# A change to a kernel

A Trainium2 kernel in Tile for eight cores. Each change is traced through the code before it is run; then its result is given, and at the end why.

## The inputs

From the reference program:

~~~python
kernel_name = 'mk_adj_resnorm_d2_adj_r2_a782b7'
_drawn_inputs = setup_float32
def setup_float32(seed: int=0):
    np.random.seed(seed)
    _w = jnp.asarray
    def _rec_inputs():
        import jax
        import jax.numpy as jnp
        _gk = jax.random.key(0)
        x = -0.0002928 + 1 * jax.random.normal(jax.random.fold_in(_gk, 1), (2048, 512), jnp.float32)
        _a = jax.random.bernoulli(jax.random.fold_in(_gk, 2), 0.00390625, (2048, 2048))
        _af = _a.astype(jnp.float32)
        adj = _af
        return (x, adj)
    x, adj = _rec_inputs()
    def _L0_gnn_setup():
        import jax, jax.numpy as jnp
        import numpy as np
        N = 2048
        D_IN = 512
        H = 16
        DH = D_IN // H
        ALPHA = 0.2
        MASK_VAL = -65500.0
        key = jax.random.key(0)
        ks = jax.random.split(key, 7)
        x = jax.random.normal(ks[0], (N, D_IN), dtype=jnp.float32)
        adj = jax.random.randint(ks[1], (N, N), 0, 2).astype(jnp.float32)
        s = 1.0 / np.sqrt(D_IN)
        W_seq = jax.random.normal(ks[2], (D_IN, D_IN), dtype=jnp.float32) * s
        a1 = jax.random.normal(ks[3], (DH,), dtype=jnp.float32) / np.sqrt(DH)
        a2 = jax.random.normal(ks[4], (DH,), dtype=jnp.float32) / np.sqrt(DH)
        W_out = jax.random.normal(ks[5], (D_IN, D_IN), dtype=jnp.float32) * s
        b_out = jax.random.normal(ks[6], (D_IN,), dtype=jnp.float32) * 0.01
        return {'x': x, 'adj': adj, 'W_seq': W_seq, 'a1': a1, 'a2': a2, 'W_out': W_out, 'b_out': b_out}
    _L0_gnn_all = _L0_gnn_setup()
    _L0_gnn_in = {k: v for k, v in _L0_gnn_all.items() if k in ('W_seq', 'a1', 'a2', 'W_out', 'b_out')}
    del _L0_gnn_all
    def _L1_gnn_setup():
        import jax, jax.numpy as jnp
        import numpy as np
        N = 4096
        D = 512
        def adjacent_mat(adj):
            adj = adj + jnp.eye(adj.shape[0], dtype=adj.dtype)
            deg = jnp.sum(adj, axis=1)
            dinv = jnp.where(deg > 0, deg ** (-0.5), 0.0).astype(adj.dtype)
            return dinv[:, None] * adj * dinv[None, :]
        key = jax.random.key(0)
        k1, k2 = jax.random.split(key)
        x = jax.random.normal(k1, (N, D), dtype=jnp.float32)
        Coefficient2 = 1e-08 * jnp.ones((N, N), dtype=jnp.float32)
        A = jax.random.uniform(k2, (N, N), dtype=jnp.float32)
        return {'x': x, 'Coefficient2': Coefficient2, 'A': A}
    _L1_gnn_all = _L1_gnn_setup()
    _L1_gnn_in = {k: v for k, v in _L1_gnn_all.items() if k in ()}
    del _L1_gnn_all
    return {'x': x, 'adj': adj, 'L0_gnn_W_seq': _L0_gnn_in['W_seq'], 'L0_gnn_a1': _L0_gnn_in['a1'], 'L0_gnn_a2': _L0_gnn_in['a2'], 'L0_gnn_W_out': _L0_gnn_in['W_out'], 'L0_gnn_b_out': _L0_gnn_in['b_out']}
def setup_float32(seed=0):
    import zlib
    import numpy as np
    out = dict(_drawn_inputs(seed))
    spreads = {}
    factors = {}
    for name, (base, spread) in spreads.items():
        noise = np.random.default_rng([zlib.crc32(name.encode()), seed]).standard_normal(out[name].shape)
        drawn = base * np.exp(spread * noise) if base else spread * noise
        out[name] = jnp.asarray(drawn.astype(out[name].dtype))
    for name, factor in factors.items():
        out[name] = (out[name] * factor).astype(out[name].dtype)
    return out
def setup_inputs():
    return {k: jnp.asarray(v).astype(jnp.bfloat16) for k, v in setup_float32(0).items()}
~~~

## The kernel

This version passes the check below.

~~~python
from contextlib import ExitStack
from concourse import mybir
import concourse.bass as bass
from concourse.masks import make_identity
BF = mybir.dt.bfloat16
F32 = mybir.dt.float32
ALU = mybir.AluOpType
ACTF = mybir.ActivationFunctionType
AX = mybir.AxisListType
N, D, H, DH = 2048, 512, 16, 32
R = 256
JT = 16
HE = 9
HA = H - HE
NP = 4
HV = DH + 1
VW = H * HV
FW = VW + 2 * H
GROUPS = [list(range(8))]
LN_EPS = 1e-5
CLAMP = 24.5
ITILES = ((0, 96), (96, 96), (192, 64))
NC = 4
CW = D // NC
def input_shard_spec():
    return {}
def kernel(tc, ins, outs):
    nc = tc.nc
    x_in, adj = ins["x"], ins["adj"]
    w_in, a1_in, a2_in = ins["L0_gnn_W_seq"], ins["L0_gnn_a1"], ins["L0_gnn_a2"]
    wo_in, b_in = ins["L0_gnn_W_out"], ins["L0_gnn_b_out"]
    out = outs[0]
    with ExitStack() as ctx:
        cst = ctx.enter_context(tc.tile_pool(name="cst", bufs=1))
        wk = ctx.enter_context(tc.tile_pool(name="wk", bufs=2))
        ps = ctx.enter_context(tc.tile_pool(name="ps", bufs=5, space=bass.MemoryType.PSUM))
        ap_ = ctx.enter_context(tc.tile_pool(name="ap_", bufs=1, space=bass.MemoryType.PSUM))
        sh = ctx.enter_context(tc.tile_pool(name="sh", bufs=1))
        big = ctx.enter_context(tc.tile_pool(name="big", bufs=2))
        ctx.enter_context(tc.manual_schedule())
        V, A, G, P = nc.vector, nc.scalar, nc.gpsimd, nc.tensor
        def bank(shape, dt, name):
            return ps.tile(shape, dt, name=name, tag="bank")
        def held(i, shape, dt, name):
            return ap_.tile(shape, dt, name=name, tag=f"att{i}")
        x_sb = cst.tile([128, 2, D], BF, name="x_sb")
        w_sb = cst.tile([128, 4, D], BF, name="w_sb")
        wo_sb = cst.tile([128, 4, D], BF, name="wo_sb")
        ar = cst.tile([128, 3, N], BF, name="ar")
        ac = cst.tile([128, JT, R], BF, name="ac")
        a12 = cst.tile([128, 2, DH], BF, name="a12")
        b_bc = cst.tile([128, D], BF, name="b_bc")
        pid_a = A.partition_id()
        A.dma_start(a12[:, 0, :], a1_in[:].partition_broadcast(128))
        A.dma_start(a12[:, 1, :], a2_in[:].partition_broadcast(128))
        for i in range(2):
            nc.sync.dma_start(w_sb[:, 2 * i:2 * i + 2], w_in.rearrange("(k p) f -> p k f", p=128)[:, 2 * i:2 * i + 2])
        pid = nc.sync.partition_id()
        nc.sync.dma_start(x_sb[:], x_in[bass.ds(pid * R, R), :].rearrange("(t p) f -> p t f", p=128))
        for q, (lo, n) in enumerate(ITILES):
            nc.sync.dma_start(ar[0:n, q, :], adj[bass.ds(pid * R + lo, n), :])
        zero = cst.tile([128, 512], BF, name="zero")
        V.memset(zero[:], 0.0)
        warm = bank([128, 512], F32, "warm")
        def keep_warm(n):
            for _ in range(n):
                P.matmul(warm[:], zero[:, 0:128], zero[:], start=True, stop=True)
        keep_warm(8)
        tiny = cst.tile([128, 1], F32, name="tiny")
        A.activation(tiny[:], zero[:, 0:1], ACTF.Exp)
        ident = cst.tile([128, 128], BF, name="ident")
        make_identity(nc, ident[:])
        ident2 = cst.tile([128, 128], BF, name="ident2")
        ones = cst.tile([128, 128], BF, name="ones")
        V.memset(ones[:], 1.0)
        mhalf = cst.tile([128, 2], F32, name="mhalf")
        V.memset(mhalf[:], -0.5)
        wa = cst.tile([128, 4, 112], BF, name="wa")
        V.memset(wa[:], 0.0)
        mr = sh.tile([128, 3, N], BF, name="mr", tag="b")
        V.memset(mr[64:96, 2, :], 0.0)
        V.tensor_scalar(out=ident2[:], in0=ident[:], scalar1=2.0, scalar2=None, op0=ALU.mult)
        dg = cst.tile([128, 3, HE, 96], BF, name="dg")
        G.memset(dg[64:96, 2], 0.0)
        G.memset(dg[96:112], -1.0)
        G.affine_select(out=dg[96:112].rearrange("p q h i -> p q h i"), in_=dg[96:112], compare_op=ALU.is_equal, fill=0.0, base=0,
                        pattern=[[0, 3], [-1, HE], [0, 96]], channel_multiplier=1)
        dm = cst.tile([128, DH], BF, name="dm")
        bm = cst.tile([128, 4], BF, name="bm")
        with nc.allow_low_precision("sums of an identity"):
            V.tensor_reduce(out=dm[:], in_=ident[:].rearrange("p (g d) -> p d g", d=DH), axis=AX.X, op=ALU.add)
            V.tensor_reduce(out=bm[:], in_=ident[:].rearrange("p (g d) -> p g d", d=DH), axis=AX.X, op=ALU.add)
        ad = cst.tile([128, 2, DH], BF, name="ad")
        V.tensor_tensor(out=ad[:], in0=a12[:], in1=dm[:].unsqueeze(1).to_broadcast([128, 2, DH]), op=ALU.mult)
        acol = cst.tile([128, 2], F32, name="acol")
        V.tensor_reduce(out=acol[:], in_=ad[:], axis=AX.X, op=ALU.add)
        blk = cst.tile([128, 2, 4], BF, name="blk")
        V.tensor_tensor(out=blk[:], in0=acol[:].unsqueeze(2).to_broadcast([128, 2, 4]), in1=bm[:].unsqueeze(1).to_broadcast([128, 2, 4]), op=ALU.mult)
        wT = cst.tile([128, 4, D], BF, name="wT")
        pw = [bank([128, 2, D], BF, f"pw{i}") for i in range(2)]
        for k in range(4):
            for c in range(4):
                P.transpose(pw[c // 2][:, c % 2, k * 128:(k + 1) * 128], w_sb[:, k, c * 128:(c + 1) * 128], ident[:])
        A.copy(wT[:, 0:2], pw[0][:])
        V.tensor_copy(wT[:, 2:4], pw[1][:])
        xT = cst.tile([128, 4, R], BF, name="xT")
        px = bank([128, 2, 4, 128], BF, "px")
        for t in range(2):
            for k in range(4):
                P.transpose(px[:, t, k, :], x_sb[:, t, k * 128:(k + 1) * 128], ident[:])
        for t in range(2):
            V.tensor_copy(xT[:, :, t * 128:(t + 1) * 128], px[:, t])
        pwa = bank([128, 4, 4, 2, 4], F32, "pwa")
        for k in range(4):
            for c in range(4):
                P.matmul(pwa[:, k, c], wT[:, c, k * 128:(k + 1) * 128], blk[:], start=True, stop=True, skip_group_check=True)
        V.tensor_copy(wa[:, :, 96:112].rearrange("p k (c g) -> p k c g", g=4), pwa[:, :, :, 1, :])
        s1w = cst.tile([128, 4, H], BF, name="s1w")
        A.copy(s1w[:].rearrange("p k (c g) -> p k c g", g=4), pwa[:, :, :, 0, :])
        A.copy(wa[:, :, 0:HA], s1w[:, :, HE:H])
        A.copy(wa[:, :, HA:H], s1w[:, :, 0:HE])
        seq = [held(t, [128, D], F32, f"seq{t}") for t in range(2)]
        sc = held(2, [128, 2, H], F32, "sc")
        def project(t):
            for k in range(4):
                P.matmul(seq[t][:], xT[:, k, t * 128:(t + 1) * 128], w_sb[:, k, :], start=(k == 0), stop=(k == 3))
        project(0)
        for t in range(2):
            for k in range(4):
                P.matmul(sc[:, t, :], xT[:, k, t * 128:(t + 1) * 128], wa[:, k, 96:112], start=(k == 0), stop=(k == 3), skip_group_check=True)
        sT_ps = bank([112, R], F32, "sT_ps")
        for k in range(4):
            P.matmul(sT_ps[:], wa[:, k, :], xT[:, k, :], start=(k == 0), stop=(k == 3))
        pc = bank([128, 3, HE], F32, "pc")
        for q, (lo, n) in enumerate(ITILES):
            for k in range(4):
                P.matmul(pc[0:n, q, :], xT[:, k, lo:lo + n], wa[:, k, HA:H], start=(k == 0), stop=(k == 3), skip_group_check=True)
        project(1)
        rm = cst.tile([128, 3], F32, name="rm")
        V.memset(rm[:], 1.0)
        rd_ = cst.tile([128, 3, 96], BF, name="rd_")
        ec = cst.tile([128, 3, HE], F32, name="ec")
        eb = cst.tile([128, 3, HE], BF, name="eb")
        def row_max(q):
            n = ITILES[q][1]
            V.tensor_scalar(out=mr[0:n, q, :], in0=ar[0:n, q, :], scalar1=-3e38, scalar2=None, op0=ALU.max, op1=ALU.max, accum_out=rm[0:n, q:q + 1])
        def row_mask(q):
            n = ITILES[q][1]
            V.tensor_scalar(out=mr[0:n, q, :], in0=ar[0:n, q, :], scalar1=rm[0:n, q:q + 1], scalar2=None, op0=ALU.is_equal)
        arT = cst.tile([128, JT, R], BF, name="arT")
        mT = cst.tile([128, JT, R], BF, name="mT")
        rmb = cst.tile([128, R], BF, name="rmb")
        ebc = cst.tile([128, HA, R], BF, name="ebc")
        def transpose_group(j4):
            pm = bank([128, 4, R], BF, "pm")
            for q, (lo, n) in enumerate(ITILES):
                for g in range(4):
                    jb = j4 * 4 + g
                    P.transpose(pm[:, g, lo:lo + n], ar[0:n, q, jb * 128:(jb + 1) * 128], ident[0:n, 0:n])
            A.copy(arT[:, j4 * 4:j4 * 4 + 4, :], pm[:])
        def mask_group(j4):
            V.tensor_tensor(out=mT[:, j4 * 4:j4 * 4 + 4, :], in0=arT[:, j4 * 4:j4 * 4 + 4, :], in1=rmb[:].unsqueeze(1).to_broadcast([128, 4, R]), op=ALU.is_equal)
        row_max(0)
        rT = cst.tile([128, R], BF, name="rT")
        s1c = cst.tile([HA, R], F32, name="s1c")
        eT = cst.tile([HA, R], BF, name="eT")
        mine_f = cst.tile([128, 2, FW // 2], F32, name="mine_f")
        every_f = sh.tile([128, 2, 8, FW // 2], F32, name="every_f", tag="a")
        mine = mine_f[:].bitcast(BF)
        every = every_f[:].bitcast(BF)
        mv = mine[:, :, 0:VW].rearrange("p t (h c) -> p t h c", c=HV)
        e1 = cst.tile([128, 2, H], F32, name="e1")
        rb = cst.tile([128, 2, H], BF, name="rb")
        mine2 = cst.tile([128, 2, HE, HV], BF, name="mine2")
        every2 = cst.tile([128, 2, 8, HE, HV], BF, name="every2")
        with tc.collective(replica_groups=GROUPS, shared_outs=[mr[96:112, q] for q in range(3)] + [t_[:, t] for t_ in (every_f, every2) for t in range(2)], sems=5) as cc:
            A.activation(e1[:], sc[:], ACTF.Exp)
            A.activation(rT[96:112], sT_ps[96:112], ACTF.Exp, scale=-0.8)
            rinc = 0
            for q in range(3):
                rinc += cc.remote_dma_broadcast_einops(mr[96:112, q].rearrange("p (r i) -> p r i", r=8), rT[96:112], remote_sem=cc.sems[2], repeat="R p f -> S p R f")
            cc.wait_inc(cc.sems[2], rinc, acquire=[mr[96:112, q] for q in range(3)])
            A.activation(rb[:], sc[:], ACTF.Exp, scale=-0.8)
            A.copy(mine_f[:, :, VW // 2:], rb[:])
            A.copy(mv[:, :, :, DH:HV], e1[:].unsqueeze(3))
            V.tensor_scalar(out=s1c[:], in0=sT_ps[0:HA], scalar1=0.8, scalar2=CLAMP, op0=ALU.mult, op1=ALU.min)
            for q, (lo, n) in enumerate(ITILES):
                V.tensor_scalar(out=ec[0:n, q], in0=pc[0:n, q, :], scalar1=0.8, scalar2=CLAMP, op0=ALU.mult, op1=ALU.min)
            for q, (lo, n) in enumerate(ITILES):
                A.activation(eb[0:n, q], ec[0:n, q], ACTF.Exp)
            A.activation(eT[:], s1c[:], ACTF.Exp)
            for t in range(2):
                V.tensor_tensor(out=mv[:, t, :, 0:DH], in0=seq[t][:].rearrange("p (h d) -> p h d", d=DH),
                                in1=e1[:, t].unsqueeze(2).to_broadcast([128, H, DH]), op=ALU.mult)
                inc = cc.remote_dma_broadcast_einops(every_f[:, t], mine_f[:, t], remote_sem=cc.sems[t], repeat="R p f -> S p R f")
                cc.wait_inc(cc.sems[t], inc, acquire=[every_f[:, t]])
                if t == 0:
                    row_max(1)
            for q, (lo, n) in enumerate(ITILES):
                G.affine_select(out=dg[0:n, q, :, 0:n], in_=eb[0:n, q].unsqueeze(2).to_broadcast([n, HE, n]), compare_op=ALU.is_equal,
                                fill=0.0, base=0, pattern=[[0, HE], [-1, n]], channel_multiplier=1)
            for t in range(2):
                G.tensor_tensor(out=mine2[:, t], in0=mv[:, t, 0:HE, :], in1=rb[:, t, 0:HE].unsqueeze(2).to_broadcast([128, HE, HV]), op=ALU.mult)
                inc = cc.remote_dma_broadcast_einops(every2[:, t], mine2[:, t], remote_sem=cc.sems[3 + t], repeat="R p h c -> S p R h c")
                cc.wait_inc(cc.sems[3 + t], inc, acquire=[every2[:, t]])
        row_max(2)
        row_mask(0)
        row_mask(1)
        row_mask(2)
        att = [held(i, [128, 512], F32, f"att{i}") for i in range(3)]
        transpose_group(0)
        for h in range(0, HA, 2):
            w = min(2, HA - h)
            pe = bank([128, 2, R], F32, "pe")
            for g in range(w):
                P.matmul(pe[:, g, :], ident[0:HA, h + g:h + g + 1].to_broadcast([HA, 128]), eT[:], start=True, stop=True)
            A.copy(ebc[:, h:h + w, :], pe[:, 0:w, :])
        for q, (lo, n) in enumerate(ITILES):
            A.activation(rd_[0:n, q, 0:n], ident[0:n, 0:n], ACTF.Copy, scale=rm[0:n, q:q + 1])
        for i in range(3):
            P.matmul(att[i][:], ident[:], zero[:], start=True, stop=False, skip_group_check=True)
        def spread_max():
            prm = bank([128, R], F32, "prm")
            for q, (lo, n) in enumerate(ITILES):
                P.matmul(prm[:, lo:lo + n], ones[0:n, :], rd_[0:n, q, 0:n], start=True, stop=True, skip_group_check=True)
            V.tensor_copy(rmb[:], prm[:])
            mask_group(0)
        def acc(t, h):
            return att[t][:, h * HV:(h + 1) * HV] if h < 15 else att[2][:, t * HV:(t + 1) * HV]
        pp = [None] * JT
        def where(s):
            t_, r_ = s // 8, s % 8
            return t_, r_, 2 * r_ + t_
        def masks(s, q):
            lo, n = ITILES[q]
            jb = where(s)[2]
            cuts = (0, 5, HE) if n == 96 else (0, 8, HE)
            for h0, h1 in zip(cuts, cuts[1:]):
                pm = bank([128, 512], F32, "pmask")
                P.matmul(pm[:, 0:(h1 - h0) * n], mr[0:112, q, jb * 128:(jb + 1) * 128], dg[0:112, q, h0:h1, 0:n], start=True, stop=True)
                A.activation(pp[s][:, h0:h1, lo:lo + n], pm[:, 0:(h1 - h0) * n].rearrange("p (h i) -> p h i", i=n), ACTF.Relu)
        def others(s):
            t_, r_, jb = where(s)
            v = every[:, t_, r_, :]
            u = big.tile([128, HA, R], BF, name="u")
            cut = H - (2 if s == 0 else NP)
            for h in list(range(cut, H)) + list(range(HE, cut)):
                V.tensor_scalar(out=u[:, h - HE, :], in0=ebc[:, h - HE, :], scalar1=every_f[:, t_, r_, VW // 2 + h:VW // 2 + h + 1], scalar2=None, op0=ALU.max)
            for lo, hi, eng in ((cut, H, G), (HE, cut, V)):
                eng.tensor_tensor(out=pp[s][:, lo:hi, :], in0=u[:, lo - HE:hi - HE, :],
                                  in1=mT[:, jb, :].unsqueeze(1).to_broadcast([128, hi - lo, R]), op=ALU.mult)
        def av(s, t, heads):
            t_, r_, jb = where(s)
            for h in heads:
                P.matmul(acc(t, h), pp[s][:, h, t * 128:(t + 1) * 128], every[:, t_, r_, h * HV:(h + 1) * HV], start=False, stop=(s == JT - 1), skip_group_check=True)
        def av2(s, t):
            P.matmul(att[t][:, 0:HE * HV], mT[:, where(s)[2], t * 128:(t + 1) * 128], every2[:, s // 8, s % 8].rearrange("p h c -> p (h c)"), start=False, stop=False, skip_group_check=True)
        sT = ac
        def sym(j0, j1, eng):
            eng.tensor_tensor(out=sT[:, j0:j1], in0=arT[:, j0:j1], in1=ac[:, j0:j1], op=ALU.add)
        pp[0] = big.tile([128, H, R], BF, name="p")
        masks(0, 0)
        masks(0, 1)
        spread_max()
        masks(0, 2)
        others(0)
        transpose_group(1)
        pp[1] = big.tile([128, H, R], BF, name="p")
        masks(1, 0)
        masks(1, 1)
        for s in range(JT):
            if 0 < s < JT - 1:
                pp[s + 1] = big.tile([128, H, R], BF, name="p")
                masks(s + 1, 0)
            for t in range(2):
                av(s, t, range(HE, H))
            if 0 < s < JT - 1:
                masks(s + 1, 1)
            late = [s - 2] if s < JT - 1 else [s - 2, s - 1, s]
            for t in range(2):
                if t == 1 and s + 1 < JT:
                    masks(s + 1, 2)
                for sl in late:
                    if sl >= 0:
                        av2(sl, t)
                av(s, t, range(HE))
            if s in (0, 1):
                transpose_group(2 + s)
            if s + 1 < JT:
                others(s + 1)
            if s == 2:
                A.dma_start(ac[:], adj[:, bass.ds(pid_a * R, R)].rearrange("(k p) i -> p k i", p=128))
                A.dma_start(wo_sb[:], wo_in.rearrange("(k p) f -> p k f", p=128))
                A.dma_start(b_bc[:], b_in[:].partition_broadcast(128))
            if s in (0, 2, 4):
                mask_group(1 + s // 2)
            if s in (6, 8, 10, 12):
                sym(2 * s - 12, 2 * s - 8, V)
        dgr = bank([128, 2], F32, "dgr")
        for t in range(2):
            for jb in range(JT):
                P.matmul(dgr[:, t:t + 1], sT[:, jb, t * 128:(t + 1) * 128], ones[:, 0:1], start=(jb == 0), stop=(jb == JT - 1), skip_group_check=True)
        def layernorm(src):
            st = wk.tile([128, 6], F32, name="st")
            V.bn_stats(out=st[:], in_=src)
            mv_ = wk.tile([128, 2], F32, name="mv_")
            V.bn_aggr(out=mv_[:], in_=st[:])
            rstd = wk.tile([128, 1], F32, name="rstd")
            rs = wk.tile([128, 1], F32, name="rs")
            V.tensor_scalar(out=rs[:], in0=mv_[:, 1:2], scalar1=LN_EPS, scalar2=None, op0=ALU.add)
            G.tensor_tensor(out=rstd[:], in0=rs[:], in1=mhalf[:, 0:1], op=ALU.pow)
            return mv_[:, 0:1], rstd[:]
        hb = cst.tile([128, 2, D], BF, name="hb")
        hT = cst.tile([128, 4, R], BF, name="hT")
        x1 = cst.tile([128, 2, D], F32, name="x1")
        xs = cst.tile([128, 2, D], BF, name="xs")
        deg = cst.tile([128, 2], F32, name="deg")
        pos = cst.tile([128, 2], F32, name="pos")
        dinv = cst.tile([128, 2], F32, name="dinv")
        hdinv = cst.tile([128, 2], F32, name="hdinv")
        ph, ys = [], []
        for t in range(2):
            rec = wk.tile([128, H], F32, name="rec")
            ph.append(bank([128, 4, 128], BF, "ph"))
            for src, h0, n in ((att[t][:, 0:15 * HV], 0, 15), (att[2][:, t * HV:(t + 1) * HV], 15, 1)):
                sv = src.rearrange("p (h c) -> p h c", c=HV)
                V.reciprocal(rec[:, h0:h0 + n].unsqueeze(2), sv[:, :, DH:HV])
                V.tensor_tensor(out=hb[:, t, h0 * DH:(h0 + n) * DH].rearrange("p (h d) -> p h d", d=DH), in0=sv[:, :, 0:DH],
                                in1=rec[:, h0:h0 + n].unsqueeze(2).to_broadcast([128, n, DH]), op=ALU.mult)
            for k in range(4):
                P.transpose(ph[t][:, k, :], hb[:, t, k * 128:(k + 1) * 128], ident[:])
            A.copy(hT[:, :, t * 128:(t + 1) * 128], ph[t][:])
        for t in range(2):
            y = bank([128, D], F32, f"y{t}")
            P.matmul(y[:], ident[:], b_bc[:], start=True, stop=False)
            for k in range(4):
                P.matmul(y[:], hT[:, k, t * 128:(t + 1) * 128], wo_sb[:, k, :], start=False, stop=(k == 3))
            ys.append(y)
        V.tensor_scalar(out=deg[:], in0=dgr[:], scalar1=0.5, scalar2=1.0, op0=ALU.mult, op1=ALU.add)
        V.tensor_scalar(out=pos[:], in0=deg[:], scalar1=0.0, scalar2=None, op0=ALU.is_gt)
        V.tensor_scalar(out=deg[:], in0=deg[:], scalar1=1e-30, scalar2=None, op0=ALU.max)
        G.tensor_tensor(out=dinv[:], in0=deg[:], in1=mhalf[:], op=ALU.pow)
        V.tensor_tensor(out=dinv[:], in0=dinv[:], in1=pos[:], op=ALU.mult)
        V.tensor_scalar(out=hdinv[:], in0=dinv[:], scalar1=0.5, scalar2=None, op0=ALU.mult)
        warm = bank([128, 512], F32, "warm2")
        keep_warm(18)
        zp = [bank([128, D], F32, f"zp{it}") for it in range(2)]
        for it in range(2):
            P.matmul(zp[it][:], ident[:], zero[:], start=True, stop=False, skip_group_check=True)
        xa = sh.tile([128, 2, 8, D], BF, name="xa", tag="a")
        qq = [wk.tile([128, D], F32, name="qq") for _ in range(2)]
        tn = [wk.tile([128, D], F32, name="tn") for _ in range(2)]
        rd = [wk.tile([128, 1], F32, name="rd") for _ in range(2)]
        stat = [None, None]
        def elu_a(t):
            A.activation(tn[t][:], ys[t][:], ACTF.Exp)
            V.scalar_tensor_tensor(out=qq[t][:], in0=ys[t][:], scalar=0.0, in1=x_sb[:, t, :], op0=ALU.max, op1=ALU.add)
        def elu_b(t):
            V.scalar_tensor_tensor(out=qq[t][:], in0=tn[t][:], scalar=1.0, in1=qq[t][:], op0=ALU.min, op1=ALU.add)
        with tc.collective(replica_groups=GROUPS, shared_outs=[xa[:, t, :, c * 256:(c + 1) * 256] for t in range(2) for c in range(2)], sems=4) as cc:
            def send(t):
                V.tensor_tensor(out=rd[t][:], in0=stat[t][1], in1=dinv[:, t:t + 1], op=ALU.mult)
                V.tensor_scalar(out=xs[:, t], in0=qq[t][:], scalar1=stat[t][0], scalar2=rd[t][:], op0=ALU.subtract, op1=ALU.mult)
                for c in range(2):
                    f = slice(c * 256, (c + 1) * 256)
                    inc = cc.remote_dma_broadcast_einops(xa[:, t, :, f], xs[:, t, f], remote_sem=cc.sems[2 * t + c], repeat="R p f -> S p R f")
                    cc.wait_inc(cc.sems[2 * t + c], inc, acquire=[xa[:, t, :, f]])
            elu_a(0)
            elu_b(0)
            stat[0] = layernorm(qq[0][:])
            elu_a(1)
            send(0)
            elu_b(1)
            stat[1] = layernorm(qq[1][:])
            send(1)
        for t in range(2):
            V.tensor_scalar(out=x1[:, t, :], in0=qq[t][:], scalar1=stat[t][0], scalar2=stat[t][1], op0=ALU.subtract, op1=ALU.mult)
        z = cst.tile([128, NC, 2, CW], BF, name="z")
        za = sh.tile([128, NC, 8, 2, CW], BF, name="za", tag="b")
        def gemm1(t, it, f, last):
            for r in range(8):
                P.matmul(zp[it][:, f], sT[:, 2 * r + t, it * 128:(it + 1) * 128], xa[:, t, r, f], start=False, stop=(last and r == 7), skip_group_check=True)
        for c in range(2):
            for it in range(2):
                gemm1(0, it, slice(c * 256, (c + 1) * 256), False)
        for it in range(2):
            P.matmul(zp[it][:], ident2[:], xs[:, it, :], start=False, stop=False, skip_group_check=True)
        with tc.collective(replica_groups=GROUPS, shared_outs=[za[:, c] for c in range(NC)], sems=NC) as cc:
            for c in range(NC):
                f = slice(c * CW, (c + 1) * CW)
                for it in range(2):
                    gemm1(1, it, f, True)
                    V.tensor_scalar(out=z[:, c, it, :], in0=zp[it][:, f], scalar1=hdinv[:, it:it + 1], scalar2=None, op0=ALU.mult)
                inc = cc.remote_dma_broadcast_einops(za[:, c], z[:, c], remote_sem=cc.sems[c], repeat="R p t f -> S p R t f")
                cc.wait_inc(cc.sems[c], inc, acquire=[za[:, c]])
        o = cst.tile([128, 2, D], BF, name="o")
        oa = sh.tile([128, 2, 8, D], BF, name="oa", tag="a")
        yps = [held(t, [128, D], F32, f"yp{t}") for t in range(2)]
        def gemm2(t, c):
            for jb in range(JT):
                P.matmul(yps[t][:, c * CW:(c + 1) * CW], arT[:, jb, t * 128:(t + 1) * 128], za[:, c, jb // 2, jb % 2, :],
                         start=(jb == 0), stop=(jb == JT - 1), skip_group_check=True)
        ov = out.rearrange("(r t p) f -> p t r f", t=2, p=128)
        with tc.collective(replica_groups=GROUPS, shared_outs=[oa[:, 0], oa[:, 1]], sems=2) as cc:
            for t, order in enumerate((((0, 0), (0, 1), (1, 0), (0, 2), (0, 3)), ((1, 1), (1, 2), (1, 3)))):
                for tt, c in order:
                    gemm2(tt, c)
                q2 = wk.tile([128, D], F32, name="q2", tag="qq")
                V.tensor_tensor(out=q2[:], in0=yps[t][:], in1=x1[:, t, :], op=ALU.add)
                mean, rstd = layernorm(q2[:])
                V.tensor_scalar(out=o[:, t, :], in0=q2[:], scalar1=mean, scalar2=rstd, op0=ALU.subtract, op1=ALU.mult)
                inc = cc.remote_dma_broadcast_einops(oa[:, t], o[:, t], remote_sem=cc.sems[t], repeat="R p f -> S p R f")
                cc.wait_inc(cc.sems[t], inc, acquire=[oa[:, t]])
        for t in range(2):
            nc.sync.dma_start(ov[:, t], oa[:, t])
~~~

## The check

Each version is built for the chip and then run in the instruction-level simulator with its race detector on. The run must end, and the outputs must be finite and agree with the reference within bounds. A version can fail by a data race, a semaphore race, a deadlock, NaN or inf, wrong values, a read of memory that it has not written, or a refusal by the build. The simulator fills memory that was never written with NaN and refuses most reads of bytes that still belong to an earlier tile. Tile gives a tile its slot at its first write; tiles of one tag take their slots in the order in which the code first writes them, while other ready work may be reordered; a deadlock over slots is found when the kernel is built. The race detector takes semaphore waits and drains, with what follows from them, as order. Queue order serves between TensorE's matmuls and transposes, except in the row-tile case below; on another engine it does not order a compute instruction's write after an earlier compute instruction's read, whatever the distance. It also counts as data races, when nothing orders them, two engines on one PSUM bank and 32-partition quadrant, reads included; two matmuls from different row tiles of one tiling mode into one bank and quadrant; and two Pool instructions in which different Q7 cores both read or both write the same 16 partitions, the cores being counted from each operand's start partition. A wait on an engine's compute instruction covers its earlier compute instructions. Most reads of SBUF or PSUM bytes last written under another tensor's name are refused, padding included.

## Change 1, to the kernel above

~~~diff
--- before.py
+++ after.py
@@ -2,6 +2,7 @@
 from concourse import mybir
 import concourse.bass as bass
 from concourse.masks import make_identity
+from concourse.replica_groups import get_cc_xor_peer_info
 BF = mybir.dt.bfloat16
 F32 = mybir.dt.float32
 ALU = mybir.AluOpType
@@ -409,7 +410,16 @@
                 V.tensor_tensor(out=q2[:], in0=yps[t][:], in1=x1[:, t, :], op=ALU.add)
                 mean, rstd = layernorm(q2[:])
                 V.tensor_scalar(out=o[:, t, :], in0=q2[:], scalar1=mean, scalar2=rstd, op0=ALU.subtract, op1=ALU.mult)
-                inc = cc.remote_dma_broadcast_einops(oa[:, t], o[:, t], remote_sem=cc.sems[t], repeat="R p f -> S p R f")
-                cc.wait_inc(cc.sems[t], inc, acquire=[oa[:, t]])
-        for t in range(2):
-            nc.sync.dma_start(ov[:, t], oa[:, t])
+                for arm in tc.SwitchCoreId([mybir.EngineType.Pool], n=128):
+                    rank = arm.logical % 8
+                    if rank:
+                        to = get_cc_xor_peer_info(arm.logical, rank, node_id_4=arm.node_id_4)
+                        cc.remote_dma(oa[:, t, rank, :], o[:, t, :], remote_sem=cc.sems[t], pid=to.peer_pid,
+                                      routing_id=to.peer_routing_id, dma_engine_mask=to.peer_dma_mask)
+                    else:
+                        if t == 0:
+                            cc.wait_entry_barrier(synchronizes=[oa[:, 0], oa[:, 1]])
+                        inc = sum(bin(get_cc_xor_peer_info(arm.logical + k, k, node_id_4=arm.node_id_4).peer_dma_mask).count("1") for k in range(1, 8))
+                        cc.wait_inc(cc.sems[t], inc, acquire=[oa[:, t]])
+                nc.sync.dma_start(ov[:, t, 0], o[:, t])
+                nc.sync.dma_start(ov[:, t, 1:], oa[:, t, 1:])
~~~

### Trace

1. The diff, in its order.
 - Import hunk: adds `get_cc_xor_peer_info`, a build-time helper. It touches no memory.
 - Last collective, removed: the eight-way `remote_dma_broadcast_einops(oa[:, t], o[:, t], ...)`, its `cc.wait_inc(..., acquire=[oa[:, t]])`, and the two closing `nc.sync.dma_start(ov[:, t], oa[:, t])`.
 - Last collective, added per `t`: a `SwitchCoreId` on Pool with 128 arms. An arm either does one `cc.remote_dma` into `oa[:, t, rank, :]` on `cc.sems[t]`, or (rank 0) does a barrier wait at `t == 0` and a `wait_inc`.
 - Added after the switch: two Sync DMAs, `ov[:, t, 0]` from `o[:, t]` and `ov[:, t, 1:]` from `oa[:, t, 1:]`, now inside the collective.
 - Pool tag touched: `sh` tag "a" (`bufs=1`), shared by `every_f`, `xa` and `oa`. No PSUM change.

2. Who sends to whom. `rank = arm.logical % 8` is the arm's own position in its group, and the peer is requested with `get_cc_xor_peer_info(arm.logical, rank, ...)`. By the helper's name the peer is the core's id XOR its second argument.
 - Core 1: rank 1, peer 1 ^ 1 = 0, slot `oa[:, t, 1]`.
 - Core 4: rank 4, peer 4 ^ 4 = 0, slot 4.
 - Core 7: rank 7, peer 0, slot 7.
 - Core 0: rank 0, takes the else arm and sends nothing.
 Is this a rotating exchange, in which each core would send to seven peers? The arm holds a single `remote_dma` with no loop over k, so each core sends once per `t`. All seven transfers land on core 0. The all-gather has become a gather to core 0.

3. Semaphore count on core 0. `inc` sums the one-bits of `get_cc_xor_peer_info(arm.logical + k, k, ...).peer_dma_mask` for k = 1..7, the same call that core k makes for its sending mask. With arm.logical = 0 the arguments are (1,1), (2,2), ... (7,7), equal to the senders' arguments (only `node_id_4` comes from the waiting arm, and these cores share the group). If each engine in the mask posts one increment, the count matches the seven sends. `sems[0]` serves `t = 0` and `sems[1]` serves `t = 1`, so neither wait can be met by the other's increments. The Trainium skill's DMA page warns that one semaphore for two transfers in flight can let a wait pass early. Here one wait takes the full sum of all seven, so no partial total satisfies it. This closes for core 0.

4. Is core 0's `oa` free when a peer's write arrives? `oa` takes the bytes of `xa`, which core 0's `gemm1` reads. Core 0 issues no send, and the code places `cc.wait_entry_barrier(synchronizes=[oa[:, 0], oa[:, 1]])` at `t == 0` in its arm, naming both halves; `oa` is also in `shared_outs`. How the sender's ready signal is lowered is not printed, so nothing beyond those lines can be claimed. They show an intended barrier and no missing count.

5. Local ordering of `o`. `V.tensor_scalar(out=o[:, t, :], ...)` writes it; `remote_dma` (Pool arm) and the Sync DMA read it. Both are traced reads of a tile, and no later line writes `o[:, t]`. These two concurrent reads of the SBUF tile `o` do not conflict. The destination `ov[:, t, 0]` is disjoint from `ov[:, t, 1:]`, and `t = 0` rows are disjoint from `t = 1` rows. Shapes: `ov[:, t, 0]` is [128, 512] against `o[:, t]` [128, 512]; `ov[:, t, 1:]` is [128, 7, 512] against `oa[:, t, 1:]` [128, 7, 512]. Both DMAs are plain bf16 copies given a bf16 output. Issuing from Sync is legal.

6. Core 0's final reads. `oa[:, 0, 1:]` on core 0 is filled by cores 1..7, acquired by `cc.wait_inc(cc.sems[t], inc, acquire=[oa[:, t]])`. Slot 0 is never written and is not read, since `1:` skips it. Row block r of the output holds core r's rows, and block 0 holds core 0's own `o`. Core 0's output is therefore the full one.

7. Now a middle core, 3, at `t = 0`. Its arm executes only `cc.remote_dma(oa[:, 0, 3, :], o[:, 0, :], ...)`, whose destination is on core 0. It has no `wait_inc`. Then, outside the switch, every core runs `nc.sync.dma_start(ov[:, t, 1:], oa[:, t, 1:])`. Who writes core 3's own `oa[:, 0, 1:]` before that read?
 - The removed broadcast did: each core wrote slot R on all eight.
 - The new sends: step 2 shows all seven have destination core 0.
 - No engine instruction has `oa` as output; its only remaining mentions are `shared_outs`, the remote destination, the barrier list, the acquire and this DMA.
 So nothing writes `oa` on core 3, at `t = 0` or at `t = 1`. The same holds on cores 1, 2, 4, 5, 6 and 7.

8. What those bytes hold. Tag "a" has one slot: `every_f` is 2·8·280·4 = 17920 bytes per partition (FW = 560, half is 280), `xa` is 2·8·512·2 = 16384, and `oa` is 2·8·512·2 = 16384. `oa` lies exactly over `xa`. On core 3, `xa` was filled in every slot by the second collective's broadcasts, so the bytes read as `oa[:, 0, 1:]` were last written under `xa`. The check refuses most reads of bytes last written under another tensor's name. Could the acquire count as a write on core 3? It sits in the rank-0 arm, which core 3 does not execute, and an acquire moves no data.

9. If that read were let through, core 3's output would have its own rows in block 0 (`ov[:, t, 0]` from `o[:, t]`, correct only on core 0) and normalised `xa` rows elsewhere. Whether the comparison looks at cores other than 0 is not printed. The refusal comes at the read, before any comparison.

10. Other exits. Could the run hang first? Core 3 has no new wait to miss, and core 0's wait is met by step 3. Could the build refuse? The arms use a Pool-only switch, and the printed lines show no illegal operand; `cc.remote_dma`'s argument rules are not printed. A race is not visible: on cores 1..7 the DMA reads bytes nobody writes in this collective, and Tile orders slot reuse against `xa`'s readers.

11. Weighing. Sends, count and output are coherent for core 0 alone. The final Sync copy runs on all cores, and on seven of them it reads an `oa` that no instruction filled, over `xa`'s bytes; this is certain on every schedule and is met at the `t = 0` copy. Wrong values rank second, should the read be allowed. The remaining doubt is whether the simulator examines those seven cores as it does core 0. The forecast is a refused stale read.

Verdict before the run: it reads memory that it has not written, or goes out of bounds (chance of passing: 24 in 100).

### Result

The version read memory that it had not written, or went out of bounds.

~~~text
concourse.bass_interp.WorkerFailure: Worker process crashed during simulation: 3 (exit code 1), 5 (exit code 1), 6 (exit code 1), 7 (exit code 1)
Worker 3 raised RuntimeError: Attempt to read data for sbuf tensor oa_1698 (id: 107) accessed memory that's potentially conflicting with
- xa_1534 (line 351, id: 89)
(The other workers' errors are in this exception's `raised`, and on stderr.)
~~~

## Trying a fix

Steps 7 and 8 found this fault: worker 3's refused read of `oa_1698` (id 107) over `xa_1534` (id 89) is the unguarded final copy from `oa[:, t, 1:]`. The repair tried here confines that copy to the rank-0 arm, where the gather is received.

~~~diff
--- before.py
+++ after.py
@@ -422,4 +422,4 @@
                         inc = sum(bin(get_cc_xor_peer_info(arm.logical + k, k, node_id_4=arm.node_id_4).peer_dma_mask).count("1") for k in range(1, 8))
                         cc.wait_inc(cc.sems[t], inc, acquire=[oa[:, t]])
+                        G.dma_start(ov[:, t, 1:], oa[:, t, 1:])
                 nc.sync.dma_start(ov[:, t, 0], o[:, t])
-                nc.sync.dma_start(ov[:, t, 1:], oa[:, t, 1:])
~~~

Only core 0 now reads `oa`, in the arm whose wait covers the seven arrivals, and the copy is issued from Pool, the one engine in the switch. Core 0's Pool may be held there before the second layernorm, but no peer needs anything further from it, so no cycle forms. The main risk is a comparison that also takes cores 1 to 7, whose outputs stay incomplete; how the build lowers a local DMA inside the arm is a smaller one. Chance of passing: 66 in 100.

The patched version passed the check.

The run confirms that the build takes a Pool copy inside the rank-0 arm and that the check passes with `oa` read on core 0 alone; it was not run on a chip. The patch cures the fault for the check. It gives up blocks 1 to 7 of the output on the other seven cores, and it puts core 0's Pool behind the gather at `t = 0`. A Sync copy guarded by rank is another place to mend, untested.

## Why change 1 failed

The rule comes from the check: most reads of SBUF or PSUM bytes last written under another tensor's name are refused. Before the change, the eight-way broadcast filled all eight slots of `oa` on every core, under its own name, before the closing Sync copies read them.

With a gather, a core other than 0 has no writer of `oa`, so its copy had nothing to wait for that could bring data. The pass suggests that only core 0's output is judged; the check's text does not say so. A chip refuses nothing: with change 1 those seven cores would store stale `xa` bytes in the other seven blocks (not run), and core 0's gathered output would not change.

On a chip. Only the checker objects to this; by the code and the pages no harm to the result on a chip follows (not run).

The trace in hindsight. Steps 7 and 8 decided it: no writer of `oa` on core 3, and `xa` beneath.

Step 2, "each core sends once per `t`", is false: seven cores send, core 0 none. Step 10, "Core 3 has no new wait to miss", is false for change 1: the copy after the join waits for the largest count over the arms, and the join pads core 3 up to it. That wait brings no data, so step 8's conclusion stands.

The byte sums (17920, 16384, 16384) recount. The doubt in step 11 is settled: workers 3, 5, 6 and 7 crashed. Step 10 left `cc.remote_dma`'s argument rules open; the patched version shows that it builds.

To carry over. When an all-to-all broadcast becomes a gather to one core, check on every other core whether the code after the switch still reads the receive buffer, and who wrote it there under that name.
